# A change to a kernel

A Trainium2 kernel in Tile for eight cores. Each change is traced through the code before it is run; then its result is given, and at the end why.

## The inputs

From the reference program:

~~~python
kernel_name = 'mk_seq_postln_d1_jaxref_r8_f12357'
~~~

The reference program's inputs, by name, type and shape, before any split over the cores:

~~~text
L0_attn_x: bfloat16 [4, 1024, 256]
L0_attn_Wq: bfloat16 [256, 256]
L0_attn_Wk: bfloat16 [256, 16]
L0_attn_Wv: bfloat16 [256, 16]
L0_attn_Wo: bfloat16 [256, 256]
L0_ffn_gate_weight: bfloat16 [32, 256]
L0_ffn_gate_up_proj: bfloat16 [32, 192, 256]
L0_ffn_down_proj: bfloat16 [32, 256, 96]
L0_ffn_similarity: bfloat16 [32, 32]
~~~

## The kernel

This version passes the check below.

~~~python
import concourse.bass as bass
from concourse import mybir
DT = mybir.dt
AF = mybir.ActivationFunctionType
ALU = mybir.AluOpType
AX = mybir.AxisListType
ET = mybir.EngineType
F32, F32R, BF16 = DT.float32, DT.float32r, DT.bfloat16
def input_shard_spec():
    return {"L0_attn_x": (("core_a", "core_b"), None, None)}
def kernel(tc, ins, outs):
    nc = tc.nc
    with (
        tc.sbuf_pool(name="const", bufs=1) as C,
        tc.sbuf_pool(name="work", bufs=2) as W,
        tc.tile_pool(name="psS", bufs=3, space=bass.MemoryType.PSUM) as PS,
        tc.tile_pool(name="psA", bufs=1, space=bass.MemoryType.PSUM) as PA,
        tc.tile_pool(name="psM", bufs=1, space=bass.MemoryType.PSUM) as PM,
        tc.manual_schedule(engines={ET.PE, ET.Activation, ET.DVE, ET.Pool, ET.SP}),
    ):
        _emit(tc, nc, ins, outs, C, W, PS, PA, PM)
def _emit(tc, nc, ins, outs, C, W, PS, PA, PM):
    x = ins["L0_attn_x"]
    out = outs[0]
    PE, V, A, G, S = nc.tensor, nc.vector, nc.scalar, nc.gpsimd, nc.sync
    TT, STT, TS = V.tensor_tensor, V.scalar_tensor_tensor, V.tensor_scalar
    xT = C.tile([128, 2, 1024], BF16, name="xT")
    for h in range(2):
        S.dma_start_transpose(out=xT[:, :, 512 * h:512 * h + 512], in_=x[0, 512 * h:512 * h + 512])
    wk = C.tile([128, 2, 16], BF16, name="wk")
    A.dma_start(out=wk[:], in_=ins["L0_attn_Wk"][:, :].rearrange("(c p) n -> p c n", p=128))
    wq = C.tile([128, 2, 256], BF16, name="wq")
    A.dma_start(out=wq[:], in_=ins["L0_attn_Wq"][:, :].rearrange("(c p) n -> p c n", p=128))
    wv = C.tile([128, 2, 16], BF16, name="wv")
    A.dma_start(out=wv[:], in_=ins["L0_attn_Wv"][:, :].rearrange("(c p) n -> p c n", p=128))
    A.preload_act_table_set("natural_log_exp_and_others")
    par_v = V.partition_id() % 2
    par_s = S.partition_id() % 2
    xown = C.tile([128, 4, 256], BF16, name="xown")
    S.dma_start(
        out=xown[:].rearrange("q i (o d) -> q i o d", o=1),
        in_=x[0].rearrange("(i q two) d -> q i two d", two=2, q=128)[:, :, bass.ds(par_s, 1), :],
    )
    gateT = C.tile([128, 2, 32], BF16, name="gateT")
    S.dma_start_transpose(out=gateT[:], in_=ins["L0_ffn_gate_weight"][:, :])
    ident = C.tile([128, 128], F32, name="ident")
    G.memset(ident[:], 1.0)
    G.affine_select(out=ident[:], in_=ident[:], pattern=[[-1, 128]], base=0, channel_multiplier=1,
                    compare_op=ALU.is_equal, fill=0.0)
    mask2 = C.tile([128, 2, 64], F32, name="mask2")
    G.memset(mask2[:], 1.0)
    for p in range(2):
        G.affine_select(out=mask2[:, p, :], in_=mask2[:, p, :], pattern=[[2, 64]], base=p, channel_multiplier=-1,
                        compare_op=ALU.is_ge, fill=0.0)
    vpad = C.tile([128, 8, 224], F32R, name="vpad")
    G.memset(vpad[:].bitcast(F32), 0.0)
    G.memset(vpad[:, :, 112:128].bitcast(F32), 1.0)
    wo = C.tile([128, 4, 256], BF16, name="wo")
    G.memset(wo[:], 0.0)
    wo_src = ins["L0_attn_Wo"][:, :].rearrange("(c r d) n -> r d c n", c=4, r=4)
    for r in range(4):
        G.dma_start(out=wo[32 * r:32 * r + 16], in_=wo_src[r])
    simr = C.tile([128, 32], BF16, name="simr")
    G.dma_start(out=simr[:], in_=ins["L0_ffn_similarity"][:, :].unsqueeze(0).to_broadcast([4, 32, 32]))
    iota32 = C.tile([128, 32], F32, name="iota32")
    G.iota(iota32[:], pattern=[[1, 32]], base=0, channel_multiplier=0, allow_small_or_imprecise_dtypes=True)
    wt4 = C.tile([128, 4], F32, name="wt4")
    G.iota(wt4[:], pattern=[[-1, 4]], base=4, channel_multiplier=0, allow_small_or_imprecise_dtypes=True)
    wn = C.tile([128, 32, 2, 96], BF16, name="wn", tag="b2")
    dn = ins["L0_ffn_down_proj"]
    for e in range(2):
        G.dma_start(out=wn[:, 16 * e:16 * e + 16].rearrange("p e s f -> p e (s f)"),
                    in_=dn[16 * e:16 * e + 16].rearrange("e (p s) f -> p e (s f)", s=2))
    woR = C.tile([128, 4, 256], F32R, name="woR")
    G.tensor_copy(woR[:], wo[:])
    sim4 = C.tile([128, 128], BF16, name="sim4")
    V.memset(sim4[:], 0.0)
    eps = C.tile([128, 1], F32, name="eps")
    V.memset(eps[:], 1e-5)
    On2 = [C.tile([128, 16, 32], F32R, name="On2_%d" % j) for j in range(2)]
    for t in On2:
        V.memset(t[:].bitcast(F32), 0.0)
    negm = C.tile([128, 1], F32, name="negm")
    V.tensor_reduce(out=negm[:], in_=ident[:].rearrange("p (g h d) -> p g h d", g=4, h=2)[:, :, 1, :],
                    axis=AX.XY, op=ALU.add)
    TS(negm[:], negm[:], -1.0, None, op0=ALU.mult)
    wkP = C.tile([128, 2, 8, 16], BF16, name="wkP")
    for c in range(2):
        V.tensor_copy(wkP[:, c], wk[:, c].unsqueeze(1).to_broadcast([128, 8, 16]))
    wqP = C.tile([128, 2, 16, 2, 16], BF16, name="wqP")
    for c in range(2):
        V.tensor_copy(wqP[:, c], wq[:, c].rearrange("p (h d) -> p h d", d=16).unsqueeze(2).to_broadcast([128, 16, 2, 16]))
    wqv = wqP[:].rearrange("p c (q r) t d -> p c q (r t d)", r=4)
    mask = C.tile([128, 1, 64], F32, name="mask")
    V.tensor_copy(mask[:], mask2[:, bass.ds(par_v, 1), :])
    gN = C.tile([128, 8, 6, 256], BF16, name="gN", tag="b1")
    gT = C.tile([128, 8, 12, 128], BF16, name="gT")
    gu_in = ins["L0_ffn_gate_up_proj"]
    wn2 = C.tile([128, 2, 8, 3, 4, 32], BF16, name="wn2", tag="b3")
    wd = C.tile([128, 24, 256], BF16, name="wd")
    def load_gate_up():
        for q in range(8):
            for e in range(4):
                S.dma_start(out=gN[32 * e:32 * e + 32, q], in_=gu_in[4 * q + e].rearrange("(s f) d -> f s d", f=32))
        for q in range(8):
            S.dma_start_transpose(out=gT[:, q], in_=gN[:, q].rearrange("p s d -> p (s d)"))
    kA = C.tile([128, 1024], BF16, name="kA")
    kB = C.tile([128, 1024], BF16, name="kB")
    xoT = C.tile([128, 2, 512], BF16, name="xoT")
    qA = C.tile([128, 4, 512], BF16, name="qA")
    def kproj(h):
        sl = slice(512 * h, 512 * h + 512)
        kps = PS.tile([128, 512], F32, name="kps", tag="s")
        for c in range(2):
            PE.matmul(kps[:], wkP[:, c], xT[:, c, sl], start=c == 0, stop=c == 1)
        A.copy(kA[:, sl], kps[:])
        return lambda: TT(kB[:, sl], kps[:], kA[:, sl], ALU.subtract)
    def own(h):
        V.tensor_copy(xoT[:, :, 256 * h:256 * h + 256].unsqueeze(3),
                      xT[:, :, 512 * h:512 * h + 512].rearrange("p c (j two) -> p c j two", two=2)[:, :, :, bass.ds(par_v, 1)])
    def qproj(i):
        sl = slice(128 * i, 128 * i + 128)
        qps = PM.tile([128, 4, 128], F32, name="qps", tag="m")
        for cc in range(4):
            for c in range(2):
                PE.matmul(qps[:, cc], wqv[:, c, cc], xoT[:, c, sl], start=c == 0, stop=c == 1)
        qH = W.tile([128, 4, 128], BF16, name="qH")
        (A.copy if i == 0 else V.tensor_copy)(qH[:], qps[:])
        STT(qA[:, :, sl], qH[:], negm[:], qps[:], op0=ALU.mult, op1=ALU.add)
    def vproj(h):
        vps = PM.tile([128, 4, 16], F32, name="vps", tag="m")
        for b in range(4):
            for c in range(2):
                PE.matmul(vps[:, b], xT[:, c, 512 * h + 128 * b:512 * h + 128 * b + 128], wv[:, c], start=c == 0, stop=c == 1)
        V.tensor_copy(vpad[:, 4 * h:4 * h + 4, 96:112], vps[:])
    own(0)
    low = kproj(0)
    low()
    qproj(0)
    load_gate_up()
    gateF = C.tile([128, 2, 32], F32, name="gateF")
    identb = C.tile([128, 128], BF16, name="identb")
    sel = C.tile([32, 8, 4, 32], BF16, name="sel")
    x1 = C.tile([128, 4, 256], F32, name="x1")
    x1b = C.tile([128, 2, 512], BF16, name="x1b")
    combT = C.tile([32, 512], BF16, name="combT")
    cwb = C.tile([128, 8, 512], BF16, name="cwb")
    def ln_stats(src):
        st = W.tile([128, 6], F32, name="st")
        V.bn_stats(st[:], src)
        mv = W.tile([128, 2], F32, name="mv", bufs=4)
        V.bn_aggr(mv[:], st[:])
        return mv
    def ln_apply(dst, src, mv):
        lv = W.tile([128, 1], F32, name="lv")
        A.activation(lv[:], mv[:, 1:2], AF.Ln, bias=eps[:], scale=1.0)
        rs = W.tile([128, 1], F32, name="rs")
        A.activation(rs[:], lv[:], AF.Exp, scale=-0.5)
        TS(dst, src, mv[:, 0:1], rs[:], op0=ALU.subtract, op1=ALU.mult)
    x1f = C.tile([128, 4, 2, 128], F32, name="x1f")
    def rsqrt_newton(dst, var):
        a = W.tile([128, 1], F32, name="nr_a")
        y = W.tile([128, 1], F32, name="nr_y")
        t = W.tile([128, 1], F32, name="nr_t")
        TT(a[:], var, eps[:], ALU.add)
        TS(t[:].bitcast(DT.int32), a[:].bitcast(DT.int32), 1, None, op0=ALU.logical_shift_right)
        TS(y[:].bitcast(DT.int32), t[:].bitcast(DT.int32), -1.0, 1597463007.0, op0=ALU.mult, op1=ALU.add)
        for n in range(4):
            o = dst if n == 3 else y[:]
            G.tensor_tensor(t[:], y[:], y[:], ALU.mult)
            G.tensor_tensor(t[:], t[:], a[:], ALU.mult)
            G.tensor_scalar(t[:], t[:], -0.5, 1.5, op0=ALU.mult, op1=ALU.add)
            G.tensor_tensor(o, y[:], t[:], ALU.mult)
    def post(i, av):
        sl = slice(128 * i, 128 * i + 128)
        tt = W.tile([128, 16, 32], F32, name="tt")
        V.transpose(tt[:].rearrange("p b d -> p (b d)"), av[:])
        r16 = W.tile([128, 16], F32, name="r16")
        V.reciprocal(r16[:], tt[:, :, 16])
        o2 = On2[i % 2]
        TT(o2[:, :, 0:16], tt[:, :, 0:16], r16[:].unsqueeze(2).to_broadcast([128, 16, 16]), ALU.mult)
        on = W.tile([128, 4, 128], F32R, name="on")
        V.transpose(on[:].rearrange("p c q -> p (c q)"), o2[:].rearrange("p b d -> p (b d)"))
        yield -3.5
        yps = PM.tile([128, 256], F32, name="yps", tag="m")
        for c in range(4):
            PE.matmul(yps[:], on[:, c], woR[:, c], start=c == 0, stop=c == 3)
        pre = W.tile([128, 256], F32, name="pre", bufs=4)
        TT(pre[:], yps[:], xown[:, i], ALU.add)
        mv = ln_stats(pre[:])
        if i == 3:
            rs = W.tile([128, 1], F32, name="rs")
            rsqrt_newton(rs[:], mv[:, 1:2])
            yield 3.0
            TS(x1[:, i], pre[:], mv[:, 0:1], rs[:], op0=ALU.subtract, op1=ALU.mult)
        else:
            yield 1.8
            ln_apply(x1[:, i], pre[:], mv)
        yield -3.0 if i < 3 else -1.5
        tps = PM.tile([128, 2, 128], F32, name="tps", tag="m")
        for c in range(2):
            PE.transpose(tps[:, c], x1[:, i, 128 * c:128 * c + 128], ident[:])
        V.tensor_copy(x1f[:, i], tps[:])
        G.tensor_copy(x1b[:, :, sl], x1f[:, i])
        ready.append(i)
        if i % 2:
            start(router(i // 2), True)
    def router(P):
        yield -1.6
        lps = PM.tile([128, 2, 32], F32, name="lps", tag="m")
        for s in range(2):
            for c in range(2):
                PE.matmul(lps[:, s], x1f[:, 2 * P + s, c], gateF[:, c], start=c == 0, stop=c == 1)
        lg = W.tile([128, 2, 40], F32, name="lg")
        V.tensor_copy(lg[:, :, 0:32], lps[:])
        ix = W.tile([128, 2, 8], DT.uint32, name="ix")
        for s in range(2):
            V.max(lg[:, s, 32:40], lg[:, s, 0:32])
        for s in range(2):
            V.max_index(ix[:, s], lg[:, s, 32:40], lg[:, s, 0:32])
        lm = W.tile([128, 2, 40], F32, name="lm")
        TT(lm[:], lg[:], lg[:, :, 32:33].to_broadcast([128, 2, 40]), ALU.subtract)
        oh = W.tile([128, 2, 8, 32], BF16, name="oh")
        TT(oh[:].rearrange("p s r e -> p (s r) e"), iota32[:].unsqueeze(1).to_broadcast([128, 16, 32]),
           ix[:].rearrange("p s r -> p (s r)").unsqueeze(2).to_broadcast([128, 16, 32]), ALU.is_equal)
        yield -3.0
        ee = W.tile([128, 2, 40], F32, name="ee")
        if P == 0:
            A.activation(ee[:], lm[:], AF.Exp)
        else:
            A.activation(lm[:], lm[:], AF.Tanh, scale=0.5)
        ohp = PM.tile([128, 2, 128], BF16, name="ohp", tag="m")
        for s in range(2):
            PE.transpose(ohp[:, s], oh[:, s, 4:8].rearrange("p j e -> p (j e)"), identb[:])
        ohT = W.tile([128, 2, 128], BF16, name="ohT")
        V.tensor_copy(ohT[:], ohp[:])
        if P:
            den = W.tile([128, 2, 40], F32, name="den")
            TS(den[:], lm[:], -1.0, 1.0, op0=ALU.mult, op1=ALU.add)
            V.reciprocal(den[:], den[:])
            STT(ee[:], lm[:], 1.0, den[:], op0=ALU.add, op1=ALU.mult)
        Z = W.tile([128, 2, 1], F32, name="Z")
        V.tensor_reduce(out=Z[:], in_=ee[:, :, 0:32], axis=AX.X, op=ALU.add)
        s8 = W.tile([128, 2, 1], F32, name="s8")
        V.tensor_reduce(out=s8[:], in_=ee[:, :, 32:40], axis=AX.X, op=ALU.add)
        STT(Z[:], Z[:], 1e-12, s8[:], op0=ALU.mult, op1=ALU.max)
        yield -2.5
        srp = PM.tile([128, 2, 4, 32], F32, name="srp", tag="m")
        for s in range(2):
            PE.matmul(srp[:, s].rearrange("p j e -> p (j e)"), ohT[:, s], sim4[:], start=True, stop=True)
        srb = W.tile([128, 2, 4, 32], BF16, name="srb")
        A.copy(srb[:], srp[:])
        V.reciprocal(Z[:], Z[:])
        w8 = W.tile([128, 2, 8], F32, name="w8")
        TT(w8[:], ee[:, :, 32:40], Z[:].to_broadcast([128, 2, 8]), ALU.mult)
        yield 1.8
        pr = W.tile([128, 2, 4, 4, 32], BF16, name="pr", bufs=1)
        for s in range(2):
            (V if P else G).tensor_tensor(pr[:, s], srb[:, s].unsqueeze(2).to_broadcast([128, 4, 4, 32]),
                                          oh[:, s, 0:4].unsqueeze(1).to_broadcast([128, 4, 4, 32]), ALU.mult)
        yield 2.0 if P == 0 else 0.5
        cand = W.tile([128, 8, 4], F32, name="cand")
        V.tensor_reduce(out=cand[:], in_=pr[:].rearrange("p s j q e -> p (s j) q e"), axis=AX.X, op=ALU.add)
        if P:
            yield 0.5
        best = W.tile([128, 8], F32, name="best")
        V.tensor_reduce(out=best[:], in_=cand[:], axis=AX.X, op=ALU.max)
        TT(cand[:], cand[:], best[:].unsqueeze(2).to_broadcast([128, 8, 4]), ALU.is_equal)
        mvw = W.tile([128, 2, 4], F32, name="mvw")
        STT(mvw[:], best[:].rearrange("p (s j) -> p s j", s=2), 0.5, w8[:, :, 4:8], op0=ALU.is_ge, op1=ALU.mult)
        TT(cand[:], cand[:], wt4[:].unsqueeze(1).to_broadcast([128, 8, 4]), ALU.mult)
        coef = W.tile([128, 2, 8], F32, name="coef")
        TT(coef[:, :, 4:8], w8[:, :, 4:8], mvw[:], ALU.subtract)
        rk = W.tile([128, 8], F32, name="rk")
        V.tensor_reduce(out=rk[:], in_=cand[:], axis=AX.X, op=ALU.max)
        yield 0.5
        TT(cand[:], cand[:], rk[:].unsqueeze(2).to_broadcast([128, 8, 4]), ALU.is_equal)
        TT(cand[:], cand[:], mvw[:].rearrange("p s j -> p (s j)").unsqueeze(2).to_broadcast([128, 8, 4]), ALU.mult)
        add = W.tile([128, 2, 4], F32, name="add")
        V.tensor_reduce(out=add[:], in_=cand[:].rearrange("p (s j) q -> p s q j", s=2), axis=AX.X, op=ALU.add)
        TT(coef[:, :, 0:4], w8[:, :, 0:4], add[:], ALU.add)
        cm = W.tile([128, 2, 8, 32], F32, name="cm", bufs=1)
        (V if P else G).tensor_tensor(cm[:].rearrange("p s r e -> p (s r) e"), oh[:].rearrange("p s r e -> p (s r) e"),
                                      coef[:].rearrange("p s r -> p (s r)").unsqueeze(2).to_broadcast([128, 16, 32]), ALU.mult)
        yield 1.8 if P == 0 else 0.5
        comb = W.tile([128, 2, 32], F32, name="comb")
        V.tensor_reduce(out=comb[:], in_=cm[:].rearrange("p s r e -> p s e r"), axis=AX.X, op=ALU.add)
        yield -2.5
        cps = PM.tile([32, 2, 128], F32, name="cps", tag="m")
        for s in range(2):
            PE.transpose(cps[:, s], comb[:, s], ident[:])
        V.tensor_copy(combT[:, 256 * P:256 * P + 256], cps[:].rearrange("p s t -> p (s t)"))
        yield -1.0
        for h in range(4):
            cb = PM.tile([128, 2, 256], F32, name="cb", tag="m")
            for q in range(2):
                PE.matmul(cb[:, q], sel[:, 2 * h + q].rearrange("p e f -> p (e f)"), combT[:, 256 * P:256 * P + 256],
                          start=True, stop=True)
            A.copy(cwb[:, 2 * h:2 * h + 2, 256 * P:256 * P + 256], cb[:])
            weighted[P] = 2 * h + 2
            yield -1.0
    def wn_copies():
        for s in range(2):
            for k in range(3):
                G.tensor_copy(wn2[:, s, :, k], wn[:, :, s].rearrange("p (q e) (k f) -> p q e k f", e=4, f=32)[:, :, :, k])
                yield
            S.dma_start_transpose(out=wd[:, :, 128 * s:128 * s + 128], in_=wn2[:, s].rearrange("p q k e f -> p (q k e f)"))
    bg = []
    ready = []
    weighted = [0, 0]
    clock = [0.0]
    def run_bg(dt):
        clock[0] += dt
        for kind in (False, True):
            due = [e for e in bg if e[0] <= clock[0] + 1e-6 and e[3] == kind]
            if due:
                e = min(due, key=lambda e: (e[2], e[0]))
                try:
                    step(e)
                except StopIteration:
                    bg.remove(e)
    def step(e):
        y = next(e[1])
        e[0], e[3] = clock[0] + abs(y), y < 0
    def start(g, low=False):
        e = [0.0, g, low, False]
        step(e)
        bg.append(e)
    def front():
        vproj(0)
        qproj(1)
        own(1)
        yield
        kproj(1)()
        yield
        vproj(1)
        V.tensor_copy(gateF[:], gateT[:])
        V.tensor_copy(identb[:], ident[:])
        yield
        qproj(2)
        yield
        for j in range(4):
            V.tensor_copy(sim4[32 * j:32 * j + 32, 32 * j:32 * j + 32], simr[32 * j:32 * j + 32])
        V.tensor_copy(sel[:].rearrange("p q e f -> p (q e) f"), ident[0:32, 0:32].unsqueeze(2).to_broadcast([32, 32, 32]))
        yield
        yield
        qproj(3)
        yield
    steps = []
    for i in range(4):
        dg = [(i, 2 * i, 0, True), (i, 2 * i + 1, 64, True)]
        fu = [(i, b, 0, False) for b in range(2 * i)]
        sl = fu[:i] + dg + fu[i:]
        for n, s in enumerate(sl):
            steps.append(s + (n == 0, n == len(sl) - 1))
    av_of = {}
    def emit_av(st, pt):
        i, b, q0, diag, first, last = st
        if first:
            av_of[i] = PA.tile([128, 4, 128], F32, name="av", tag="a")
        av = av_of[i]
        for r in range(4):
            PE.matmul(av[:, :, q0:128], vpad[:, b, 96 - 32 * r:224 - 32 * r], pt[:, r, :, 0:128 - q0],
                      start=first and r == 0, stop=last and r == 3)
        if last:
            start(post(i, av[:].rearrange("p c q -> p (c q)")))
    pend = []
    fr = front()
    wc = wn_copies()
    for n, st in enumerate(steps):
        i, b, q0, diag, first, last = st
        nq = 128 - q0
        s = [PS.tile([128, 2, 512], F32, name="s", tag="s") for _ in range(2)]
        for t, (kk, rows) in enumerate(((kA, 32), (kB, 16))):
            for r in range(4):
                PE.matmul(s[r // 2][:, r % 2, 0:4 * nq], kk[32 * r:32 * r + rows, 128 * b:128 * b + 128],
                          qA[32 * r:32 * r + rows, :, 128 * i + q0:128 * i + 128], start=t == 0, stop=t == 1)
        pt = W.tile([128, 4, 4, nq], F32R, name="pt", tag="pt", bufs=3)
        for h in range(2):
            A.activation(pt[:, 2 * h:2 * h + 2].rearrange("p r c q -> p r (c q)"), s[h][:, :, 0:4 * nq], AF.Exp, scale=0.25)
        pend.append((st, pt))
        if len(pend) > 2:
            emit_av(*pend.pop(0))
        next(fr, None)
        run_bg(1.8 if nq == 128 else 1.0)
        if diag:
            for h, eng in ((0, G), (1, V)):
                m = pt[:, 2 * h:2 * h + 2, :, 0:64]
                eng.tensor_tensor(m.rearrange("p r c q -> p (r c) q"), m.bitcast(F32).rearrange("p r c q -> p (r c) q"),
                                  mask[:].to_broadcast([128, 8, 64]), ALU.mult)
        elif n >= 5:
            next(wc, None)
    while pend:
        emit_av(*pend.pop(0))
        run_bg(1.0)
    while 2 not in ready:
        run_bg(1.0)
    hT = C.tile([128, 24, 512], BF16, name="hT", tag="b1")
    A.preload_act_table(AF.Silu)
    def m1(q, k):
        n = 3 * q + k
        gu = PS.tile([128, 2, 512], F32, name="gu", tag="s")
        for t in range(2):
            for c in range(2):
                PE.matmul(gu[:, t, 0:384], gT[:, q, (3 * t + k) * 2 + c, :], x1b[:, c, 0:384], start=c == 0, stop=c == 1)
        sg = W.tile([128, 384], BF16, name="sg", bufs=3)
        A.activation(sg[:], gu[:, 0, 0:384], AF.Silu)
        if n % 2:
            ub = W.tile([128, 384], BF16, name="ub", bufs=2)
            A.copy(ub[:], gu[:, 1, 0:384])
            TT(hT[:, n, 0:384], ub[:], sg[:], ALU.mult)
        else:
            TT(hT[:, n, 0:384], gu[:, 1, 0:384], sg[:], ALU.mult)
    def m2(q):
        gu = PS.tile([128, 2, 512], F32, name="gu", tag="s")
        for t in range(2):
            for k in range(3):
                for c in range(2):
                    PE.matmul(gu[:, t, 128 * k:128 * k + 128], gT[:, q, (3 * t + k) * 2 + c, :], x1b[:, c, 384:512],
                              start=c == 0, stop=c == 1)
        sg = W.tile([128, 384], BF16, name="sg", bufs=3)
        A.activation(sg[:], gu[:, 0, 0:384], AF.Silu)
        hs = hT[:, 3 * q:3 * q + 3, 384:512]
        TT(hs, gu[:, 1, 0:384].rearrange("p (k j) -> p k j", k=3), sg[:].rearrange("p (k j) -> p k j", k=3), ALU.mult)
    wdone = [0, 0]
    def apply_weights(done, n=8):
        for P in range(2):
            while wdone[P] < min(weighted[P], done) and n:
                q = wdone[P]
                wdone[P] += 1
                n -= 1
                hs = hT[:, 3 * q:3 * q + 3, 256 * P:256 * P + 256]
                (V if P else G).tensor_tensor(hs, hs, cwb[:, q, 256 * P:256 * P + 256].unsqueeze(1).to_broadcast([128, 3, 256]),
                                              ALU.mult)
    for n in range(24):
        m1(n // 3, n % 3)
        run_bg(0.65)
        apply_weights(n // 3)
    while 3 not in ready:
        run_bg(1.0)
    for q in range(8):
        m2(q)
        run_bg(0.8)
        if q == 0:
            apply_weights(8)
    fin = []
    mine = C.tile([128, 4, 256], BF16, name="mine")
    for i in range(4):
        if i == 2:
            while bg:
                run_bg(1.0)
                apply_weights(8)
            A.preload_act_table_set("natural_log_exp_and_others")
        y = PS.tile([128, 256], F32, name="y", tag="s")
        for n in range(24):
            PE.matmul(y[:], hT[:, n, 128 * i:128 * i + 128], wd[:, n], start=n == 0, stop=n == 23)
            if i < 2 and n % 4 == 3:
                run_bg(0.45)
                apply_weights(8)
        pre = W.tile([128, 256], F32, name="pre", bufs=4)
        TT(pre[:].rearrange("p (d s) -> p d s", s=2), y[:].rearrange("p (s d) -> p d s", s=2),
           x1[:, i].rearrange("p (d s) -> p d s", s=2), ALU.add)
        fin.append((i, pre, ln_stats(pre[:])))
        if i >= 2:
            for j, p_, mv in fin:
                ln_apply(mine[:, j], p_[:], mv)
            fin.clear()
    every = C.tile([128, 8, 1024], BF16, name="every", tag="b3")
    with tc.collective(replica_groups=[list(range(8))], shared_outs=[every[:]], sems=1) as cc:
        (recv,) = cc.sems
        cc.remote_dma_broadcast_einops(every[:], mine[:].rearrange("p i d -> p (i d)"), remote_sem=recv,
                                       repeat="R p f -> S p R f")
        cc.wait_inc(recv, 16, acquire=[every[:]])
    ov = out[:, :, :].rearrange("b (i q p) d -> b p q i d", p=2, q=128)
    for R in range(8):
        (S if R % 2 else A).dma_start(out=ov[R // 2, R % 2], in_=every[:, R].rearrange("q (i d) -> q i d", i=4))
~~~

## The check

Each version is built for the chip and then run in the instruction-level simulator with its race detector on. The run must end, and the outputs must be finite and agree with the reference within bounds. A version can fail by a data race, a semaphore race, a deadlock, NaN or inf, wrong values, a read of memory that it has not written, or a refusal by the build. The simulator fills memory that was never written with NaN and refuses most reads of bytes that still belong to an earlier tile. Tile gives a tile its slot at its first write; tiles of one tag take their slots in the order in which the code first writes them, while other ready work may be reordered; a deadlock over slots is found when the kernel is built.

## Change 1, to the kernel above

~~~diff
--- before.py
+++ after.py
@@ -1,5 +1,6 @@
 import concourse.bass as bass
 from concourse import mybir
+from concourse.libnrt import PhysicalAddress, get_dma_mask_from_physical, logical_to_physical_core_id
 DT = mybir.dt
 AF = mybir.ActivationFunctionType
 ALU = mybir.AluOpType
@@ -443,34 +444,43 @@
         run_bg(0.8)
         if q == 0:
             apply_weights(8)
-    fin = []
-    mine = C.tile([128, 4, 256], BF16, name="mine")
-    for i in range(4):
-        if i == 2:
-            while bg:
-                run_bg(1.0)
-                apply_weights(8)
-            A.preload_act_table_set("natural_log_exp_and_others")
-        y = PS.tile([128, 256], F32, name="y", tag="s")
-        for n in range(24):
-            PE.matmul(y[:], hT[:, n, 128 * i:128 * i + 128], wd[:, n], start=n == 0, stop=n == 23)
-            if i < 2 and n % 4 == 3:
-                run_bg(0.45)
-                apply_weights(8)
-        pre = W.tile([128, 256], F32, name="pre", bufs=4)
-        TT(pre[:].rearrange("p (d s) -> p d s", s=2), y[:].rearrange("p (s d) -> p d s", s=2),
-           x1[:, i].rearrange("p (d s) -> p d s", s=2), ALU.add)
-        fin.append((i, pre, ln_stats(pre[:])))
-        if i >= 2:
-            for j, p_, mv in fin:
-                ln_apply(mine[:, j], p_[:], mv)
-            fin.clear()
-    every = C.tile([128, 8, 1024], BF16, name="every", tag="b3")
-    with tc.collective(replica_groups=[list(range(8))], shared_outs=[every[:]], sems=1) as cc:
-        (recv,) = cc.sems
-        cc.remote_dma_broadcast_einops(every[:], mine[:].rearrange("p i d -> p (i d)"), remote_sem=recv,
-                                       repeat="R p f -> S p R f")
-        cc.wait_inc(recv, 16, acquire=[every[:]])
-    ov = out[:, :, :].rearrange("b (i q p) d -> b p q i d", p=2, q=128)
-    for R in range(8):
-        (S if R % 2 else A).dma_start(out=ov[R // 2, R % 2], in_=every[:, R].rearrange("q (i d) -> q i d", i=4))
+    mine = [C.tile([128, 256], BF16, name="mine%d" % i) for i in range(4)]
+    every = C.tile([128, 4, 8, 256], BF16, name="every", tag="b3")
+    ov = out[:, :, :].rearrange("b (i q p) d -> i q b (p d)", p=2, q=128)
+    with tc.collective(replica_groups=[list(range(8))], shared_outs=[every[:]], sems=4) as cc:
+        for i in range(4):
+            if i == 2:
+                while bg:
+                    run_bg(1.0)
+                    apply_weights(8)
+                A.preload_act_table_set("natural_log_exp_and_others")
+            y = PS.tile([128, 256], F32, name="y", tag="s")
+            for n in range(24):
+                PE.matmul(y[:], hT[:, n, 128 * i:128 * i + 128], wd[:, n], start=n == 0, stop=n == 23)
+                if i < 2 and n % 4 == 3:
+                    run_bg(0.45)
+                    apply_weights(8)
+            pre = W.tile([128, 256], F32, name="pre", bufs=4)
+            TT(pre[:].rearrange("p (d s) -> p d s", s=2), y[:].rearrange("p (s d) -> p d s", s=2),
+               x1[:, i].rearrange("p (d s) -> p d s", s=2), ALU.add)
+            mv = ln_stats(pre[:])
+            if i == 3:
+                ln_apply(mine[i][:], pre[:], mv)
+            else:
+                rs = W.tile([128, 1], F32, name="rs", bufs=4)
+                rsqrt_newton(rs[:], mv[:, 1:2])
+                TS(mine[i][:], pre[:], mv[:, 0:1], rs[:], op0=ALU.subtract, op1=ALU.mult)
+        for arm in tc.SwitchCoreId([ET.Pool, ET.SP, ET.Activation]):
+            rank = arm.logical % 8
+            phys = [logical_to_physical_core_id(arm.logical - rank + r, arm.node_id_4, trn_type="TRN2") for r in range(8)]
+            to = PhysicalAddress.from_phys(phys[0])
+            for i in range(4):
+                cc.remote_dma(every[:, i, rank], mine[i][:], remote_sem=cc.sems[i], pid=to.pnc, routing_id=to.rid,
+                              dma_engine_mask=get_dma_mask_from_physical(phys[rank], phys[0]))
+            if rank == 0:
+                total = sum(get_dma_mask_from_physical(p, phys[0]).bit_count() for p in phys)
+                for i in range(4):
+                    cc.wait_inc(cc.sems[i], total, acquire=[every[:, i]])
+                    for h, eng in ((0, S), (1, A)):
+                        eng.dma_start(out=ov[i][:, 2 * h:2 * h + 2],
+                                      in_=every[:, i].rearrange("q (b p) d -> q b (p d)", p=2)[:, 2 * h:2 * h + 2])
~~~

### Trace

1. The diff in order.
 - Import: three `libnrt` names for physical core addresses and DMA engine masks.
 - `mine`: one [128,4,256] tile becomes four [128,256] bf16 tiles, `mine0` to `mine3`.
 - `every`: [128,8,1024] becomes [128,4,8,256] bf16, still tag `b3`.
 - `ov`: now `i q b (p d)`.
 - `tc.collective` opens before the down-projection loop with `sems=4`.
 - LayerNorm: i = 0..2 use `rsqrt_newton` and a `rs` tile with `bufs=4`; i = 3 uses `ln_apply`. `fin` is gone.
 - Sends: `SwitchCoreId` over Pool, SP and Activation; four `remote_dma` per core to rank 0. Rank 0 alone waits and stores.

2. Slot of `every`. 4·8·256 = 8192 elements, 16384 B, the size of the old `every`. The earlier tile of `b3` is `wn2`, whose last readers are the two `S.dma_start_transpose(out=wd...)`. Does opening the collective earlier create a cycle? Those transposes are emitted by `wn_copies` during the attention loop. Non-diagonal steps number 0+2+4+6 = 12, and those with n >= 5 number 11, since only one falls in n < 5 (i=1 has fu[:1], dg, fu[1:], at n = 2..5, so non-diagonal n are 2 and 5). The generator finishes on its seventh call, so both transposes precede the collective. The slot can be released without anything inside the collective.

3. Early opening and remote writes. Could a peer write `every` on core 0 while `wn2` still lives there? `shared_outs=[every[:]]` names the buffer at entry. Tile orders it after `wn2`, and the collective owns the ready exchange. The Trainium skill's hang page warns about crossbar transposes in flight with remote writes, semaphore-only ones included. Tile serializes transposes against remote-DMA sends, and every DMA transpose of the kernel is emitted before entry. On the receiving side, the release of `wn2` waits for the `wd` transposes, and the `gT` transposes precede them on SP. Issue order there proves no completion. However, every core's payload depends on its own `gT` and `wd`, and core 0's ready follows its `wd` transposes. Whether core 0's `gT` is also drained is covered by Tile's transpose tracking, not by a printed line.

4. The loop, by hand. i = 0: 24 matmuls into `y`, [128,256] fp32 = 1024 B, inside one bank. `run_bg` runs after n = 3, 7, ..., 23. Then `TT` makes `pre`, `ln_stats` makes `mv`, and Newton makes `rs`. i = 2: the remaining `bg` is drained before the matmuls, so the weights on `hT` are emitted before the reads of columns 256..511, as before. i = 3: `ln_apply` runs after the `natural_log_exp_and_others` preload at i = 2. For i = 0 and 1 no Ln or Exp is called, so the earlier delay through `fin` is not needed.

5. Newton tiles. `nr_a`, `nr_y` and `nr_t` have two slots. Call i = 2 takes the slots of i = 0, whose readers are all emitted earlier. The Pool chain reads and writes SBUF only: `t`, `y`, `a` and `rs`. No PSUM operand reaches Pool. The final iteration writes `rs` through `dst`, so `TS(mine[i][:] ...)` reads a written tile. `mv[:, 0:1]` and `rs` are both fp32 pointer scalars, which satisfies the skill's rule on matching dtypes. The seed `1597463007.0` goes through fp32, off by at most some tens of units in the integer pattern, and four iterations absorb that. LayerNorm's variance here is positive and near order one; numerically this is the path already taken for i = 3 in `post`.

6. `rs` with `bufs=4`. Elsewhere `rs` has the pool's two slots under the same default tag. Could this be refused? The other repeated tags printed with `bufs` (`pre`, `sg`) agree at each place, so no line shows a mixed count working. What the builder does with it is not visible. As to liveness, `post(3)` holds its `rs` over a yield but ends before `while 3 not in ready` exits. Thus even two slots would serve the final loop without a cycle. Space grows by two tiny slots.

7. Semaphores. Each slice i has its own `cc.sems[i]`. The old wait was 16 for eight sources, two increments per source. The new `total` is the sum of mask bit counts over the eight `phys` to `phys[0]`, and each sender passes the mask `get_dma_mask_from_physical(phys[rank], phys[0])`. The same function is used on both sides with the same arguments, so expectation and arrivals agree if each masked engine posts one. No two slices share a semaphore, so the skill's warning about two in-flight DMAs filling one count does not apply across slices. Within a slice the full sum is awaited, so a partial arrival cannot pass.

8. Data layout. Sender `rank` writes `every[:, i, rank]`, [128,256], from `mine[i]`, [128,256]: equal shapes, partitions in dim 0. Ranks 0..7 fill all eight places, rank 0 included through a send to itself. At store time `q (b p) d -> q b (p d)` gives [128,4,512] with rank = 2b+p. `ov[i]` is [128,4,512], token 256i+2q+p, and `(p d)` is contiguous. The old map was `ov[R // 2, R % 2]` with the same token order. h = 0 and 1 store b = 0..1 and 2..3, disjoint in DRAM. All four i cover 1024 tokens.

9. Order of send and store. `mine[i]` is last written by DVE; the remote read is a tracked access of that tile. `wait_inc(..., acquire=[every[:, i]])` precedes the SP and ACT stores of the same region. On ranks 1..7 `every` is never read, so unwritten bytes there do no harm.

10. Removed stores. Previously each of the eight cores stored all of `out`; now ranks 1..7 store nothing. If each core's copy were compared, seven copies would hold unwritten memory. Which copy is compared is not shown. The explicit gather to rank 0 is complete for that copy.

11. Weighing. Slots, layout, counts and scalars close. The open points are the output copies of ranks 1..7 and the mixed `bufs`; neither is decided by a printed line. The riskiest new access is the SP and ACT read of `every[:, i]`, closed by `cc.wait_inc(cc.sems[i], total, acquire=[every[:, i]])`. The forecast is a pass, with moderate doubt.

Verdict before the run: it passes the check (chance of passing: 64 in 100).

### Result

The version was refused by the build.

~~~text
AssertionError: In a pool, same tags must have the same bufs, align_bytes and offset, but bufs 4 != 2 or align_bytes 32 != 32 or offset None != None for rs
~~~

## Trying a fix

Step 6 asked whether the mixed count could be refused. The message's `bufs 4` is the final loop's `rs`, its 2 the `work` pool's default, used in `ln_apply` and `post`. The alignments agree. Dropping `bufs=4` restores one count, and two slots suffice, as step 6 found.

~~~diff
--- before.py
+++ after.py
@@ -468,5 +468,5 @@
                 ln_apply(mine[i][:], pre[:], mv)
             else:
-                rs = W.tile([128, 1], F32, name="rs", bufs=4)
+                rs = W.tile([128, 1], F32, name="rs")
                 rsqrt_newton(rs[:], mv[:, 1:2])
                 TS(mine[i][:], pre[:], mv[:, 0:1], rs[:], op0=ALU.subtract, op1=ALU.mult)
~~~

All three `rs` places now agree, and `mv`, `pre` and `sg` already agree with themselves. With two slots, each later `rs` waits only for a `TS` emitted two tiles earlier, so no cycle arises. The refusal may have hidden a second fault: whether each masked engine posts one increment so that `total` matches, and whether ranks 1 to 7 may leave `out` unwritten. Those are the main doubts; a pass is still likelier. Chance of passing: 70 in 100.

The patched version was refused by the build.

~~~text
(StreamTranspose: I-360)Source Kernel "test_kernel:timed_kernel"File "kernel.py",line 184 [INTERNAL_ERROR] [NCC_IXCG864] ISA check failed - Please open a support ticket at https:/issues/new. You may also be able to obtain more information using the 'XLA_IR_DEBUG' and 'XLA_HLO_DEBUG' environment variables.
~~~

### A second try, on top of the first

The first fault is gone: the `rs` counts agree, and another refusal shows. Counted in the patched version, `line 184` is the second `V.transpose` of `post`, from `o2` to `on`. The message names no operand or reason. What sets this StreamTranspose apart from the accepted one at line 178 is that both operands are `F32R` in SBUF; that one goes from `av` to `tt`, both `F32`. Likely that type is refused. The change leaves the line alone, so why the kernel above built is not shown. The transpose needs plain `F32` operands, while the matmul still needs an `F32R` `on`. By then `tt` has had its last read, so it can take the transpose of `o2` read as `F32`, and a `V.tensor_copy` can write `on`.

~~~diff
--- before.py
+++ after.py
@@ -182,5 +182,6 @@
         TT(o2[:, :, 0:16], tt[:, :, 0:16], r16[:].unsqueeze(2).to_broadcast([128, 16, 16]), ALU.mult)
         on = W.tile([128, 4, 128], F32R, name="on")
-        V.transpose(on[:].rearrange("p c q -> p (c q)"), o2[:].rearrange("p b d -> p (b d)"))
+        V.transpose(tt[:].rearrange("p b d -> p (b d)"), o2[:].bitcast(F32).rearrange("p b d -> p (b d)"))
+        V.tensor_copy(on[:].rearrange("p c q -> p (c q)"), tt[:].rearrange("p b d -> p (b d)"))
         yield -3.5
         yps = PM.tile([128, 256], F32, name="yps", tag="m")
~~~

The transpose then has the types of line 178, and both operands hold 512 elements per partition. Reusing `tt` adds no space; its earlier reads by `V.reciprocal` and `TT` come first on the same engine and are tracked. The values in `on` stay the same, since `o2` was already written as `F32R`. The doubt is that the message gives no reason, so the type may be innocent, and the counts in `total` are still untested. Chance of passing: 50 in 100.

The patched version passed the check.

The run confirms that both refusals are gone and that the counts and outputs satisfy the check; the patched version was not run on a chip. Dropping `bufs=4` cures the `rs` fault and gives up two of the slots the change asked for. "Likely that type is refused" and "The transpose needs plain `F32` operands" are not borne out: the kernel above was built with the same `F32R` transpose. The rewrite adds one copy per `post`. It is a way round the second refusal, not a cure of a known fault; why it was needed stays open.

## Why change 1 failed

The rule comes from the first message: in a pool, creations with one tag must agree in `bufs`, `align_bytes` and `offset`. A tile given only a name takes that name as its tag. In the passing kernel every printed `rs` used the pool's default, so the counts agreed.

For the second refusal, no rule can be drawn. The message gives no reason, and the same transpose was accepted in the kernel above. The build refuses these versions, so no program exists and nothing reaches a chip.

The trace in hindsight. Step 6 went wrong. It found the exact line and asked the right question, "Could this be refused?", then left it with "What the builder does with it is not visible" and argued liveness instead. Step 11 carried it on as an open point and forecast a pass. The printed code pointed the other way: `pre` and `sg` repeat their `bufs` at each creation, and every earlier `rs` takes the default. Step 6's liveness argument holds: the patched version runs with two slots.

Step 5's estimate of the seed error holds. Near 1.6e9 fp32 values are 128 apart, and the constant rounds by 33. Multiplying by -1.0 is exact. For a variance near one the shifted integer is near 5.3e8 and its conversion is off by up to 16, while the sum is near 1.06e9, where fp32 values are 64 apart, so it is off by up to 32. Together that is some tens of units, which four iterations absorb.

Step 9 calls `wait_inc` part of an order without saying that it executes nothing by default; the stores wait because they read a buffer named in `acquire=`.

Step 10's open point is settled for this check: the patched version passes although ranks 1..7 store nothing. Step 2's count of eleven non-diagonal steps with n >= 5 is right.

No step foresaw the refusal at the second transpose of `post`, a line the change leaves alone. The second try blamed its type although the kernel above had been built with it.

To carry over. When a change creates a tile under a tag already used in the same pool (its name, if no tag is given), compare its `bufs`, `align_bytes` and `offset` with every other creation of that tag, defaults included; the build refuses a tag whose creations differ in one of them. Before blaming a line for a new refusal, check whether an earlier version with that same line was accepted.
